# A change to a kernel

A Trainium2 kernel in raw Bass. Each change is traced through the code before it is run; then its result is given, and at the end why.

## The inputs

From the reference program:

~~~python
kernel_name = 'mk_adj_preln_d2_adj_r2_85e8ca'
~~~

The reference program's inputs, by name, type and shape:

~~~text
x: float32 [32, 256, 256]
adj: float32 [32, 256, 256]
L0_gnn_W: float32 [256, 512]
L1_gnn_W1: float32 [512, 256]
L1_gnn_b1: float32 [512]
L1_gnn_gamma: float32 [512]
L1_gnn_beta: float32 [512]
L1_gnn_W2: float32 [256, 512]
L1_gnn_b2: float32 [256]
~~~

## The kernel

This version passes the check below. Parts that the changes do not touch are left out, as marked.

~~~python
from contextlib import ExitStack
import concourse.bass as bass
from concourse import mybir
ALU = mybir.AluOpType
ACT = mybir.ActivationFunctionType
F32 = mybir.dt.float32
F32R = mybir.dt.float32r
P = 128
EPS_LN = 1e-5
EPS_DEG = 1e-6
TINY = 1.1754944e-38
class Graph:
    def __init__(self, round_, off, total):
        self.round, self.off, self.total = round_, off, total
        self.slot, self.slot4 = off % 2, off % 4
        self.last = isinstance(round_, int) and off == total - 1
        self.exists = not isinstance(round_, int) or 0 <= off < total
    def plus(self, n):
        return Graph(self.round, self.off + n, self.total)
    def index(self):
        return self.round * 4 + self.off
    def count(self, per, part=None):
        return self.round * (4 * per) + (per * self.off + (per if part is None else part))
    def dma_count(self):
        return self.round * 32 + 16 * (self.off // 2 + 1)
    def spread_count(self):
        return self.round * 32 + 16 * ((self.off - 1) // 2)
    def x_count(self):
        return self.round * 16 + 16 * (self.off // 4 + 1)
def gnn_two_layers_kernel(nc, x, xT, adjT, WabT, W1T, b1, gamma, beta, W2T, b2, out):
    B, N, F = x.shape
    O2 = WabT.shape[1]
    HID = W1T.shape[1]
    NC, HC = N // P, HID // P
# ... lines 35 to 39 left out
    with ExitStack() as ctx:
        def sb(name, shape, dt=F32):
            return ctx.enter_context(nc.sbuf_tensor(name, shape, dt))
        def sem(name):
            return ctx.enter_context(nc.semaphore(name))
# ... lines 45 to 82 left out
        HT = sb("HT", [P, NC, N], F32R)
        cnt, cnt1, Be, Be_lo = (sb(n, [P, NC]) for n in ("cnt", "cnt1", "Be", "Be_lo"))
        Be_hi = sb("Be_hi", [P, NC], F32R)
        B_hi, B_lo = sb("B_hi", [P, NC, N + 2], F32R), sb("B_lo", [P, NC, N + 2], F32R)
        A_hi = [sb(f"A_hi{i}", [P, NC, N], F32R) for i in range(4)]
        A_lo = [sb(f"A_lo{i}", [P, NC, N], F32R) for i in range(4)]
        D, Drec = sb("D", [P, NC]), sb("Drec", [P, NC])
        Dn = [sb(f"Dn{i}", [P, NC]) for i in range(4)]
        uT_hi, uT_lo = sb("uT_hi", [P, NC, N], F32R), sb("uT_lo", [P, NC, N], F32R)
        g = sb("g", [P, NC, HID])
        gsum, nmean3, var3 = (sb(n, [P, NC]) for n in ("gsum", "nmean3", "var3"))
        squares = sb("squares", [P, NC, HID])
        ve3, rstd3 = sb("ve3", [P, NC]), sb("rstd3", [P, NC])
        stats3, mv3 = sb("stats3", [P, NC, 6]), sb("mv3", [P, NC, 2])
        ve_last, rstd_last_s = sb("ve_last", [P, NC]), sb("rstd_last", [P, NC])
        gT_hi, gT_lo = sb("gT_hi", [P, NC, HC, P], F32R), sb("gT_lo", [P, NC, HC, P], F32R)
        q = sb("q", [P, NC, F])
        q_hi, q_lo = sb("q_hi", [P, NC, F], F32R), sb("q_lo", [P, NC, F], F32R)
        y = [sb(f"y{i}", [P, NC, F]) for i in range(2)]
        bank = [ctx.enter_context(nc.psum_tensor(f"bank{i}", [P, 512], F32)) for i in range(8)]
        def chunks(t):
            return t[:, :].rearrange("p (c n) -> p c n", c=NC)
        ps_R = [bank[1], bank[2]]
        ps_A = [bank[4], bank[7]]
        ps_gT = [bank[c][:, :].rearrange("p (o n) -> p o n", o=HC) for c in (0, 1)]
        ps_q = [bank[7], bank[6]]
        ps_mean, ps_cb = bank[6][:, 0:F], bank[7][:, 0:F]
        ps_mean1 = [bank[i][:, 0:N] for i in (6, 0, 6)]
        def z_T(g):
            return zT if isinstance(g.round, int) and g.off < 3 else chunks(bank[3])
        def ps_QV(g):
            return [bank[3], bank[5]] if isinstance(g.round, int) and g.off == 1 else [bank[2], bank[3]]
        def ps_uT(g):
            return chunks(bank[3] if g.last else bank[0])
        def ps_w1(g):
            return [bank[4], bank[2]] if g.last else [bank[5], bank[6]]
        def ps_y(g):
            if not isinstance(g.round, int) or g.off < B - 3:
                return [bank[5][:, 0:F], bank[5][:, F:2 * F]]
            return [bank[i][:, 0:F] for i in ((5, 2), (5, 3), (4, 2))[g.off - (B - 3)]]
        w1_loaded, w2_loaded, rows_loaded, y_last_stored = map(sem, ("w1_loaded", "w2_loaded", "rows_loaded", "y_last_stored"))
        wab_loaded = [sem(f"wab_loaded{i}") for i in range(NC)]
        mean_stored = [sem(f"mean_stored{i}") for i in range(2)]
        mean_spread = [sem(f"mean_spread{i}") for i in range(2)]
        x_loaded = [sem(f"x_loaded{i}") for i in range(4)]
        xT_loaded = [sem(f"xT_loaded{i}") for i in range(2)]
        adj_loaded = [sem(f"adj_loaded{i}") for i in range(2)]
        y_stored = [sem(f"y_stored{i}") for i in range(2)]
        names = ("const_zeroed const_ready "
                 "wab_hi_ready wab_ready w1_hi_ready w1_ready w2_scaled w2_sums_ready w2_centred cb_summed cb_ready w2_mean_ready w2g_ready stats3_ready mv3_ready ve_last_ready rstd_last_ready y_last_ready y_last_done w2_hi_ready w2_ready "
                 "mean1_ready QV_ready R_ready A_ready uT_ready w1out_ready gT_ready q_ready y_ready "
                 "adj_hi_ready QV_copied uT_hi_ready B_hi_ready g_ready hT_hi_ready gT_hi_ready A_hi_ready "
                 "h2_ready q_hi_ready "
                 "V_lo_ready stats1_ready mv1_ready uT_lo_ready HT_ready cnt1_ready Be_ready Be_hi_ready Be_lo_ready y_done conv1_ready "
                 "B_lo_ready nmean3_ready var3_ready deg_ready rdeg_ready agg_ready gT_lo_ready x1_ready "
                 "stats2_ready mv2_ready hT_lo_ready A_lo_ready Drec_ready Dn_ready h2_hi_ready qf_ready "
                 "adj_lo_ready w_lo_ready ve1_ready rstd1_ready zT_ready ve3_ready rstd3_ready ve2_ready rstd2_ready "
                 "norm2_ready x1b_ready h2_lo_ready q_lo_ready ypart_ready").split()
        s = {n: sem(n) for n in names}
        (const_zeroed, const_ready,
         wab_hi_ready, wab_ready, w1_hi_ready, w1_ready, w2_scaled, w2_sums_ready, w2_centred, cb_summed, cb_ready, w2_mean_ready, w2g_ready, stats3_ready, mv3_ready, ve_last_ready, rstd_last_ready, y_last_ready, y_last_done, w2_hi_ready, w2_ready,
         mean1_ready, QV_ready, R_ready, A_ready, uT_ready, w1out_ready, gT_ready, q_ready, y_ready,
         adj_hi_ready, QV_copied, uT_hi_ready, B_hi_ready, g_ready, hT_hi_ready, gT_hi_ready, A_hi_ready,
         h2_ready, q_hi_ready,
         V_lo_ready, stats1_ready, mv1_ready, uT_lo_ready, HT_ready, cnt1_ready, Be_ready, Be_hi_ready, Be_lo_ready, y_done, conv1_ready,
         B_lo_ready, nmean3_ready, var3_ready, deg_ready, rdeg_ready, agg_ready, gT_lo_ready, x1_ready,
         stats2_ready, mv2_ready, hT_lo_ready, A_lo_ready, Drec_ready, Dn_ready, h2_hi_ready, qf_ready,
         adj_lo_ready, w_lo_ready, ve1_ready, rstd1_ready, zT_ready, ve3_ready, rstd3_ready, ve2_ready, rstd2_ready,
         norm2_ready, x1b_ready, h2_lo_ready, q_lo_ready, ypart_ready) = (s[n] for n in names)
        LOOP_FROM, LOOP_ROUNDS = 1, (B - 5) // 4
        def run(eng, step, fill, drain):
            for part in fill:
                part()
            with eng.Fori(0, LOOP_ROUNDS) as r:
                for j in range(4):
                    step(Graph(r, LOOP_FROM + j, B))
            for b in range(LOOP_FROM + 4 * LOOP_ROUNDS, B - 2):
                step(Graph(0, b, B))
            drain()
        g0, g1, g2, g3, g4 = (Graph(0, k, B) for k in range(5))
        z0, z1, z2 = (Graph(0, B - 3 + k, B) for k in range(3))
        block = ctx.enter_context(nc.Block())
        @block.sync
        def _(sp):
            def load_x(g):
                if g.plus(-4).exists:
                    sp.wait_ge(x1_ready, g.plus(-4).count(1))
                sp.dma_start(x_s[g.slot4][:, :, :], x_v[g.index()]).then_inc(x_loaded[g.slot4], 16)
            def load_xT(g):
                if g.plus(-2).exists:
                    sp.wait_ge(zT_ready, g.plus(-2).count(1))
                sp.dma_start(xT_s[g.slot][:, :, :], xT_v[g.index()]).then_inc(xT_loaded[g.slot], 16)
            def load_adj(g):
                if g.plus(-2).exists:
                    sp.wait_ge(w_lo_ready, g.plus(-2).count(1))
                sp.dma_start(adjT_s[g.slot][:, :, :], adjT_v[g.index()]).then_inc(adj_loaded[g.slot], 16)
            def store_means(g):
                sp.wait_ge(mv1_ready, g.count(1))
                sp.dma_start(mean_row[g.slot][:, :], mv1[g.slot][:, :, 0],
                             allow_slow_non_contiguous=True).then_inc(mean_stored[g.slot], 16)
            def spread_means(g):
                sp.wait_ge(mean_stored[g.slot], g.spread_count())
                sp.dma_start(mean_bc[g.slot][:, :],
                             mean_row[g.slot][:, :].unsqueeze(1).to_broadcast([1, P, N])).then_inc(mean_spread[g.slot], 16)
            def store_y(g):
                sp.wait_ge(y_done, g.count(1))
                sp.dma_start(out_v[g.index()], y[g.slot][:, :, :]).then_inc(y_stored[g.slot], 16)
            def step(b):
                done, far, next_ = b.plus(-1), b.plus(3), b.plus(4)
                if next_.exists:
                    load_x(next_)
                if far.exists:
                    load_xT(far)
                    load_adj(far)
                    spread_means(far)
                if done.exists:
                    store_y(done)
                if next_.exists:
                    store_means(next_)
# ... lines 202 to 222 left out
            def drain():
                store_y(z0)
                store_y(z1)
                for c in range(NC):
                    sp.wait_ge(y_last_done, c + 1)
                    sp.dma_start(out_v[z2.index()][:, c, :], y[z2.slot][:, c, :]).then_inc(y_last_stored, 16)
                for g in (z0, z1):
                    sp.wait_ge(y_stored[g.slot], g.dma_count())
                sp.wait_ge(y_last_stored, 16 * NC)
            run(sp, step, [fill, lambda: step(g0)], drain)
        @block.gpsimd
        def _(pool):
# ... lines 235 to 248 left out
            def w1_low():
                pool.wait_ge(w1_hi_ready, 1)
                for k in range(NC):
                    for o in range(2):
                        cols = slice(o * F, (o + 1) * F)
                        i = pool.tensor_tensor(W1_lo[:, k, cols], W1T_raw[:, k, cols], W1_hi[:, k, cols].bitcast(F32),
                                               ALU.subtract)
                i.then_inc(w1_ready, 1)
            def gamma_mean():
                pool.wait_ge(w2_loaded, 48)
                pool.tensor_tensor(gamma_n[:, :], gamma_s[:, :], per_hidden[:, 0:HC], ALU.mult).then_inc(w2_scaled, 1)
            def w2_centre(o):
                pool.tensor_tensor(W2c[:, o, :], W2g[:, o, :], w2_mean[:, :], ALU.subtract).then_inc(w2_centred, 1)
            def w2_low():
                pool.wait_ge(w2_hi_ready, 1)
                for o in range(HC):
                    i = pool.tensor_tensor(W2_lo[:, o, :], W2c[:, o, :], W2_hi[:, o, :].bitcast(F32), ALU.subtract)
                i.then_inc(w2_ready, 1)
            def B_low_first():
                pool.wait_ge(Be_lo_ready, 1)
                pool.tensor_tensor(B_lo[:, :, 0:N], HT[:, :, :].bitcast(F32),
                                   Be_lo[:, :].unsqueeze(2).to_broadcast([P, NC, N]), ALU.mult).then_inc(B_lo_ready, NC)
            def q_low(g):
                for c in range(NC):
                    pool.wait_ge(q_hi_ready, g.count(NC, c + 1))
                    pool.tensor_tensor(q_lo[:, c, :], q[:, c, :], q_hi[:, c, :].bitcast(F32),
                                       ALU.subtract).then_inc(q_lo_ready, 1)
            def norm2(g):
                pool.wait_ge(mv2_ready, g.count(1))
                pool.tensor_tensor(ve2[:, :], mv2[:, :, 1], eps_ln[:, :], ALU.add)
                pool.tensor_tensor(nm2[:, :], mv2[:, :, 0], neg_one[:, :], ALU.mult).then_inc(ve2_ready, 1)
                pool.wait_ge(ve2_ready, g.count(1))
                pool.tensor_tensor(rstd2[:, :], ve2[:, :], neg_half[:, :], ALU.pow).then_inc(rstd2_ready, 1)
                pool.wait_ge(rstd2_ready, g.count(1))
                pool.tensor_tensor(nmr2[:, :], nm2[:, :], rstd2[:, :], ALU.mult).then_inc(norm2_ready, 1)
            def adj_low(g):
                pool.wait_ge(adj_hi_ready, g.count(1))
                pool.tensor_tensor(adj_lo[:, :, :], adjT_s[g.slot][:, :, :], adj_hi[:, :, :].bitcast(F32),
                                   ALU.subtract).then_inc(adj_lo_ready, 1)
            def h2_low(g):
                pool.wait_ge(h2_hi_ready, g.count(1))
                pool.tensor_tensor(h2_lo[:, :, :], h2[:, :, :], h2_hi[:, :, :].bitcast(F32),
                                   ALU.subtract).then_inc(h2_lo_ready, 1)
            def rstd_1(g):
                if g.plus(-1).exists:
                    pool.wait_ge(rstd1_ready, g.plus(-1).count(1))
                pool.wait_ge(mv1_ready, g.count(1))
                pool.tensor_tensor(ve1[:, :], mv1[g.slot][:, :, 1], eps_ln[:, :], ALU.add).then_inc(ve1_ready, 1)
                pool.wait_ge(ve1_ready, g.count(1))
                if g.plus(-2).exists:
                    pool.wait_ge(V_lo_ready, g.plus(-2).count(NC))
                pool.tensor_tensor(rstd1[g.slot][:, :], ve1[:, :], neg_half[:, :], ALU.pow).then_inc(rstd1_ready, 1)
            def rstd_3(g):
                pool.wait_ge(var3_ready, g.count(1))
                pool.tensor_tensor(ve3[:, :], var3[:, :], eps_ln[:, :], ALU.add).then_inc(ve3_ready, 1)
                pool.wait_ge(ve3_ready, g.count(1))
                pool.tensor_tensor(rstd3[:, :], ve3[:, :], neg_half[:, :], ALU.pow).then_inc(rstd3_ready, 1)
            def w_low(g):
                pool.wait_ge(B_hi_ready, g.count(1))
                pool.tensor_tensor(B_lo[:, :, N:N + 1], adjT_s[g.slot][:, :, 0:1],
                                   B_hi[:, :, N:N + 1].bitcast(F32), ALU.subtract).then_inc(w_lo_ready, 1)
            def x1_b2(g):
                pool.wait_ge(x1_ready, g.count(1))
                if g.plus(-2).exists:
                    pool.wait_ge(y_stored[g.slot], g.plus(-2).dma_count())
                pool.tensor_tensor(y[g.slot][:, :, :], x1[:, :, :], b2_bc[:, :, :],
                                   ALU.add).then_inc(x1b_ready, 1)
            def y_part(g):
                pool.wait_ge(x1b_ready, g.count(1))
                pool.wait_ge(h2_ready, g.count(1))
                pool.tensor_tensor(y[g.slot][:, :, :], y[g.slot][:, :, :], h2[:, :, :],
                                   ALU.add).then_inc(ypart_ready, 1)
# ... lines 321 to 339 left out
            def fill():
# ... lines 341 to 350 left out
                rstd_1(g2)
                pool.wait_ge(w2g_ready, 1)
                pool.wait_ge(w2_mean_ready, 1)
                pool.wait_ge(h2_lo_ready, 1)
                w2_centre(0)
# ... lines 356 to 370 left out
            def rstd_last(c):
                pool.wait_ge(mv3_ready, c + 1)
                pool.tensor_tensor(ve_last[:, c:c + 1], mv3[:, c, 1:2], eps_ln[:, c:c + 1], ALU.add).then_inc(ve_last_ready, 1)
                pool.wait_ge(ve_last_ready, c + 1)
                pool.tensor_tensor(rstd_last_s[:, c:c + 1], ve_last[:, c:c + 1], neg_half[:, c:c + 1],
                                   ALU.pow).then_inc(rstd_last_ready, 1)
            def drain():
                q_low(z0)
                norm2(z2)
                rstd_3(z1)
                q_low(z1)
                x1_b2(z2)
                y_part(z2)
                rstd_last(0)
                rstd_last(1)
            run(pool, step, [fill], drain)
        @block.scalar
        def _(act):
            def wab_high(k):
                act.wait_ge(wab_loaded[k], 16)
                act.activation(Wab_hi[:, k, :], WabT_raw[:, k, :], ACT.Copy).then_inc(wab_hi_ready, 1)
            def w1_high():
                act.wait_ge(w1_loaded, 16)
                act.activation(W1_hi[:, :, :], W1T_raw[:, :, :], ACT.Copy).then_inc(w1_hi_ready, 1)
            def mean_copy():
                act.wait_ge(w2_sums_ready, 1)
                act.activation(w2_mean[:, :], ps_mean, ACT.Copy).then_inc(w2_mean_ready, 1)
            def w2_scale():
                for o in range(HC):
                    i = act.activation(W2g[:, o, :], W2T_raw[:, o, :], ACT.Copy, scale=gamma_s[:, o:o + 1])
                i.then_inc(w2g_ready, 1)
            def w2_high():
                act.wait_ge(w2_centred, HC)
                act.activation(W2_hi[:, :, :], W2c[:, :, :], ACT.Copy).then_inc(w2_hi_ready, 1)
            def cb_copy():
                act.wait_ge(cb_summed, 1)
                act.activation(cb_bc[:, :], ps_cb, ACT.Copy).then_inc(cb_ready, 1)
            def V_high(g, c):
                act.wait_ge(rstd1_ready, g.count(1))
                act.wait_ge(QV_ready, g.count(NC, c + 1))
                act.activation(V_hi[:, c, 0:F], ps_QV(g)[c][:, F:2 * F], ACT.Copy,
                               scale=rstd1[g.slot][:, c:c + 1])
            def Q_copy(g, c):
                if isinstance(g.round, int) and g.off == 1:
                    act.wait_ge(agg_ready, g0.count(1))
                act.activation(Q1[:, c, :], ps_QV(g)[c][:, 0:F], ACT.Copy,
                               scale=rstd1[g.slot][:, c:c + 1]).then_inc(QV_copied, 1)
            def A_high(g, c):
                act.wait_ge(A_ready, g.count(NC, c + 1))
                act.activation(A_hi[g.slot4][:, c, :], ps_A[c][:, 0:N], ACT.Copy).then_inc(A_hi_ready, 1)
            def gT_high(g, c):
                act.wait_ge(gT_ready, g.count(NC, c + 1))
                act.activation(gT_hi[:, c, :, :], ps_gT[c], ACT.Copy).then_inc(gT_hi_ready, 1)
            def uT_high(g):
                act.wait_ge(uT_ready, g.count(1))
                act.activation(uT_hi[:, :, :], ps_uT(g), ACT.Copy).then_inc(uT_hi_ready, 1)
            def q_high(g, c):
                act.wait_ge(qf_ready, g.count(NC, c + 1))
                act.activation(q_hi[:, c, :], q[:, c, :], ACT.Copy).then_inc(q_hi_ready, 1)
            def hT_high(g):
                act.wait_ge(zT_ready, g.count(1))
                act.activation(hT_hi[g.slot][:, :, :], z_T(g)[:, :, :], ACT.Relu).then_inc(hT_hi_ready, 1)
            def relu_g(g_, c):
                act.wait_ge(conv1_ready, g_.count(NC, c + 1))
                act.activation(g[:, c, :], g[:, c, :], ACT.Relu, accum_out=gsum[:, c:c + 1]).then_inc(g_ready, 1)
            def adj_high(g):
                act.wait_ge(adj_loaded[g.slot], g.dma_count())
                if g.plus(-1).exists:
                    act.wait_ge(R_ready, g.plus(-1).count(NC))
                act.activation(adj_hi[:, :, :], adjT_s[g.slot][:, :, :], ACT.Copy).then_inc(adj_hi_ready, 1)
            def mean_3(g):
                act.wait_ge(g_ready, g.count(NC))
                act.activation(nmean3[:, :], gsum[:, :], ACT.Copy,
                               scale=-(HID ** -1.5)).then_inc(nmean3_ready, 1)
            def h_2(g):
                act.wait_ge(norm2_ready, g.count(1))
                for c in range(NC):
                    i = act.activation(h2[:, c, :], x1[:, c, :], ACT.Relu, scale=rstd2[:, c:c + 1],
                                       bias=nmr2[:, c:c + 1])
                i.then_inc(h2_ready, 1)
            def h2_high(g):
                act.wait_ge(h2_ready, g.count(1))
                act.activation(h2_hi[:, :, :], h2[:, :, :], ACT.Copy).then_inc(h2_hi_ready, 1)
            def squares_3(g_):
                act.wait_ge(nmean3_ready, g_.count(1))
                for c in range(NC):
                    i = act.activation(squares[:, c, :], g[:, c, :], ACT.Square, scale=HID ** -0.5,
                                       bias=nmean3[:, c:c + 1], accum_out=var3[:, c:c + 1])
                i.then_inc(var3_ready, 1)
            def Be_high(g):
                act.wait_ge(Be_ready, g.count(1))
                act.activation(Be_hi[:, :], Be[:, :], ACT.Copy).then_inc(Be_hi_ready, 1)
            def B_high(g):
                act.wait_ge(Be_ready, g.count(1))
                if g.plus(-1).exists:
                    act.wait_ge(A_ready, g.plus(-1).count(NC))
                act.activation(B_hi[:, :, N:N + 1], adjT_s[g.slot][:, :, 0:1], ACT.Copy)
                for c in range(NC):
                    i = act.activation(B_hi[:, c, 0:N], HT[:, c, :].bitcast(F32), ACT.Copy, scale=Be[:, c:c + 1])
                i.then_inc(B_hi_ready, 1)
            def B_low(g):
                act.wait_ge(Be_lo_ready, g.count(1))
                for c in range(NC):
                    act.activation(B_lo[:, c, 0:N], HT[:, c, :].bitcast(F32), ACT.Copy,
                                   scale=Be_lo[:, c:c + 1]).then_inc(B_lo_ready, 1)
            def step(b):
# ... lines 477 to 489 left out
            def round_from_adj(b):
# ... lines 491 to 493 left out
                if b.exists:
                    for c in range(NC):
                        relu_g(b, c)
                if b.exists:
                    gT_high(b, 0)
                if first.exists:
                    A_high(first, 1)
                if b.exists:
                    gT_high(b, 1)
                    mean_3(b)
                if first.exists:
# ... lines 505 to 540 left out
                Q_copy(g1, 1)
                cb_copy()
                B_high(g1)
                uT_high(g0)
                hT_high(g2)
                w2_high()
                A_high(g1, 0)
                round_from_adj(g0)
            def drain():
                uT_high(z1)
                B_low(z2)
                q_high(z0, 0)
                q_high(z0, 1)
                relu_g(z1, 0)
                A_high(z2, 0)
                relu_g(z1, 1)
                A_high(z2, 1)
                gT_high(z1, 0)
                h_2(z2)
                h2_high(z2)
                gT_high(z1, 1)
                mean_3(z1)
                squares_3(z1)
                uT_high(z2)
                q_high(z1, 0)
                q_high(z1, 1)
                relu_g(z2, 0)
                relu_g(z2, 1)
                gT_high(z2, 0)
                gT_high(z2, 1)
                q_high(z2, 0)
                q_high(z2, 1)
            run(act, step, [fill], drain)
        @block.vector
        def _(dve):
            def wab_low(k):
                dve.wait_ge(wab_hi_ready, k + 1)
                dve.tensor_tensor(Wab_lo[:, k, :], WabT_raw[:, k, :], Wab_hi[:, k, :].bitcast(F32),
                                  ALU.subtract).then_inc(wab_ready, 1)
            def low_half(ready, count, out_, whole, hi, lo_ready):
                dve.wait_ge(ready, count)
                dve.tensor_tensor(out_, whole, hi.bitcast(F32), ALU.subtract).then_inc(lo_ready, 1)
            def V_low(g, c):
                dve.wait_ge(QV_copied, g.count(NC, c + 1))
                dve.scalar_tensor_tensor(out=V_lo[:, c, :], in0=ps_QV(g)[c][:, F:2 * F],
                                         scalar=rstd1[g.slot][:, c:c + 1], in1=V_hi[:, c, 0:F].bitcast(F32),
                                         op0=ALU.mult, op1=ALU.subtract).then_inc(V_lo_ready, 1)
            def final_q(g, c):
                dve.wait_ge(q_ready, g.count(NC, c + 1))
                dve.scalar_tensor_tensor(out=q[:, c, :], in0=ps_q[c][:, 0:F], scalar=rstd3[:, c:c + 1],
                                         in1=cb_bc[:, :], op0=ALU.mult, op1=ALU.add).then_inc(qf_ready, 1)
            def conv1(g_, c):
                dve.wait_ge(w1out_ready, g_.count(NC, c + 1))
                dve.scalar_tensor_tensor(out=g[:, c, :], in0=ps_w1(g_)[c][:, :], scalar=Dn[g_.slot4][:, c:c + 1],
                                         in1=b1_bc[:, :], op0=ALU.mult, op1=ALU.add).then_inc(conv1_ready, 1)
            def A_low(g, c):
                dve.wait_ge(A_hi_ready, g.count(NC, c + 1))
                dve.tensor_scalar(D[:, c:c + 1], ps_A[c][:, N:N + 1], TINY, None, ALU.max)
                dve.tensor_tensor(A_lo[g.slot4][:, c, :], ps_A[c][:, 0:N],
                                  A_hi[g.slot4][:, c, :].bitcast(F32), ALU.subtract).then_inc(A_lo_ready, 1)
            def D_rec(g):
                dve.wait_ge(A_lo_ready, g.count(NC))
                dve.reciprocal(Drec[:, :], D[:, :]).then_inc(Drec_ready, 1)
            def D_n(g):
                dve.wait_ge(Drec_ready, g.count(1))
                dve.scalar_tensor_tensor(out=Dn[g.slot4][:, :], in0=D[:, :], scalar=TINY, in1=Drec[:, :],
                                         op0=ALU.is_gt, op1=ALU.mult).then_inc(Dn_ready, 1)
            def hT_low(g):
                dve.wait_ge(hT_hi_ready, g.count(1))
                dve.scalar_tensor_tensor(out=hT_lo[g.slot][:, :, :], in0=z_T(g)[:, :, :], scalar=0.0,
                                         in1=hT_hi[g.slot][:, :, :].bitcast(F32), op0=ALU.max,
                                         op1=ALU.subtract).then_inc(hT_lo_ready, 1)
            def by_chunk(t):
                return t[:, :, :].rearrange("p f (c n) -> p f c n", c=NC)
            def node_row(t):
                return t[:, :].rearrange("p (n c) -> p c n", c=NC)
            def centre_xT(g):
                first_three = isinstance(g.round, int) and g.off < 3
                dve.wait_ge(xT_loaded[g.slot], g.dma_count())
                if first_three:
                    dve.wait_ge(mean1_ready, g.count(1))
                else:
                    dve.wait_ge(mean_spread[g.slot], g.spread_count())
                if g.plus(-1).exists:
# ... lines 625 to 634 left out
            def stats_1(g):
                if g.plus(-2).exists:
                    dve.wait_ge(rstd1_ready, g.plus(-2).count(1))
                dve.wait_ge(x_loaded[g.slot4], g.x_count())
                for c in range(NC):
                    i = dve.bn_stats(stats1[:, c, :], x_s[g.slot4][:, c, :])
                i.then_inc(stats1_ready, 1)
                dve.wait_ge(stats1_ready, g.count(1))
            def aggr_1(g):
                for c in range(NC):
                    i = dve.bn_aggr(mv1[g.slot][:, c, :], stats1[:, c, :])
                i.then_inc(mv1_ready, 1)
            def degrees(g):
                for c in range(NC):
                    dve.wait_ge(R_ready, g.count(NC, c + 1))
                    i = dve.tensor_scalar(deg[:, c:c + 1], ps_R[c][:, F:F + 1], EPS_DEG, None, ALU.max)
                i.then_inc(deg_ready, 1)
            def deg_rec(g):
                dve.wait_ge(deg_ready, g.count(1))
                dve.reciprocal(rdeg[:, :], deg[:, :]).then_inc(rdeg_ready, 1)
            def aggregate(g):
                dve.wait_ge(rdeg_ready, g.count(1))
                for c in range(NC):
                    i = dve.scalar_tensor_tensor(out=ps_R[c][:, 0:F], in0=ps_R[c][:, 0:F], scalar=rdeg[:, c:c + 1],
                                                 in1=Q1[:, c, :], op0=ALU.mult, op1=ALU.add)
                i.then_inc(agg_ready, 1)
            def residual(g):
                dve.wait_ge(agg_ready, g.count(1))
                if g.plus(-1).exists:
                    dve.wait_ge(x1b_ready, g.plus(-1).count(1))
                for c in range(NC):
                    i = dve.scalar_tensor_tensor(out=x1[:, c, :], in0=ps_R[c][:, 0:F], scalar=0.0,
                                                 in1=x_s[g.slot4][:, c, :], op0=ALU.max, op1=ALU.add)
                i.then_inc(x1_ready, 1)
            def stats_2(g):
                dve.wait_ge(x1_ready, g.count(1))
                for c in range(NC):
                    i = dve.bn_stats(stats2[:, c, :], x1[:, c, :])
                i.then_inc(stats2_ready, 1)
            def aggr_2(g):
                for c in range(NC):
                    i = dve.bn_aggr(mv2[:, c, :], stats2[:, c, :])
                i.then_inc(mv2_ready, 1)
            def H_T(g):
                dve.wait_ge(adj_loaded[g.slot], g.dma_count())
                if g.plus(-1).exists:
                    dve.wait_ge(A_ready, g.plus(-1).count(NC))
                for c in range(NC):
                    i = dve.tensor_scalar(HT[:, c, :], adjT_s[g.slot][:, c, :], 0.0, None, ALU.not_equal,
                                          ALU.add, accum_out=cnt[:, c:c + 1])
                i.then_inc(HT_ready, 1)
            def count_1(g):
                dve.wait_ge(HT_ready, g.count(1))
                dve.tensor_scalar(cnt1[:, :], cnt[:, :], 1.0, None, ALU.max).then_inc(cnt1_ready, 1)
            def B_e(g):
                dve.wait_ge(cnt1_ready, g.count(1))
                dve.reciprocal(Be[:, :], cnt1[:, :]).then_inc(Be_ready, 1)
            def Be_high(g):
                dve.wait_ge(Be_ready, g.count(1))
                dve.tensor_copy(Be_hi[:, :], Be[:, :]).then_inc(Be_hi_ready, 1)
            def Be_low(g):
                low_half(Be_hi_ready, g.count(1), Be_lo[:, :], Be[:, :], Be_hi[:, :], Be_lo_ready)
            def B_low(g):
                dve.wait_ge(Be_lo_ready, g.count(1))
                for c in range(NC):
                    dve.tensor_scalar(B_lo[:, c, 0:N], HT[:, c, :].bitcast(F32), Be_lo[:, c:c + 1], None,
                                      ALU.mult).then_inc(B_lo_ready, 1)
            def gT_low(g, c):
                low_half(gT_hi_ready, g.count(NC, c + 1), gT_lo[:, c, :, :], ps_gT[c], gT_hi[:, c, :, :], gT_lo_ready)
            def uT_low(g):
                low_half(uT_hi_ready, g.count(1), uT_lo[:, :, :], ps_uT(g), uT_hi[:, :, :], uT_lo_ready)
            def h2_low(g):
                low_half(h2_hi_ready, g.count(1), h2_lo[:, :, :], h2[:, :, :], h2_hi[:, :, :], h2_lo_ready)
            def final_y(g):
                dve.wait_ge(y_ready, g.count(1))
                dve.wait_ge(ypart_ready, g.count(1))
                for c in range(NC):
                    i = dve.scalar_tensor_tensor(out=y[g.slot][:, c, :], in0=ps_y(g)[c],
                                                 scalar=Dn[g.slot4][:, c:c + 1], in1=y[g.slot][:, c, :],
                                                 op0=ALU.mult, op1=ALU.add)
                i.then_inc(y_done, 1)
            def step(b):
                done, first, ahead, next_ = b.plus(-1), b.plus(1), b.plus(2), b.plus(4)
# ... lines 718 to 732 left out
                if b.exists:
                    dve.wait_ge(Dn_ready, b.count(1))
                    conv1(b, 0)
                if ahead.exists:
                    hT_low(ahead)
                if b.exists:
                    conv1(b, 1)
                if first.exists:
                    residual(first)
# ... lines 742 to 749 left out
                if b.exists:
                    gT_low(b, 0)
                if first.exists:
                    A_low(first, 1)
                if done.exists:
                    final_y(done)
                if b.exists:
                    gT_low(b, 1)
                if ahead.exists:
                    B_e(ahead)
# ... lines 760 to 772 left out
            def fill():
# ... lines 774 to 820 left out
                dve.wait_ge(Dn_ready, 1)
                conv1(g0, 0)
                hT_low(g2)
                conv1(g0, 1)
                residual(g1)
                stats_2(g1)
# ... lines 827 to 830 left out
                count_1(g2)
                gT_low(g0, 0)
                A_low(g1, 1)
                gT_low(g0, 1)
                B_e(g2)
                stats_1(g4)
# ... lines 837 to 839 left out
                V_low(g2, 0)
                D_n(g1)
                Be_low(g2)
                V_low(g2, 1)
            def stats_3(c):
                dve.wait_ge(g_ready, z2.count(NC, c + 1))
                dve.bn_stats(stats3[:, c, :], g[:, c, :]).then_inc(stats3_ready, 1)
            def aggr_3(c):
                dve.bn_aggr(mv3[:, c, :], stats3[:, c, :]).then_inc(mv3_ready, 1)
            def final_q_last(c):
                dve.wait_ge(rstd_last_ready, c + 1)
                dve.wait_ge(q_ready, z2.count(NC, c + 1))
                dve.scalar_tensor_tensor(out=q[:, c, :], in0=ps_q[c][:, 0:F], scalar=rstd_last_s[:, c:c + 1],
                                         in1=cb_bc[:, :], op0=ALU.mult, op1=ALU.add).then_inc(qf_ready, 1)
            def q_low(c):
                low_half(q_hi_ready, z2.count(NC, c + 1), q_lo[:, c, :], q[:, c, :], q_hi[:, c, :], q_lo_ready)
            def final_y_last(c):
                dve.wait_ge(y_last_ready, c + 1)
                dve.wait_ge(ypart_ready, z2.count(1))
                dve.scalar_tensor_tensor(out=y[z2.slot][:, c, :], in0=ps_y(z2)[c], scalar=Dn[z2.slot4][:, c:c + 1],
                                         in1=y[z2.slot][:, c, :], op0=ALU.mult, op1=ALU.add).then_inc(y_last_done, 1)
            def drain():
                uT_low(z1)
                degrees(z2)
                dve.wait_ge(rstd3_ready, z0.count(1))
                final_q(z0, 0)
                deg_rec(z2)
                final_q(z0, 1)
                aggregate(z2)
                dve.wait_ge(Dn_ready, z1.count(1))
                conv1(z1, 0)
                residual(z2)
                stats_2(z2)
                dve.wait_ge(stats2_ready, z2.count(1))
                aggr_2(z2)
                conv1(z1, 1)
                A_low(z2, 0)
                A_low(z2, 1)
                D_rec(z2)
                gT_low(z1, 0)
                D_n(z2)
                h2_low(z2)
                gT_low(z1, 1)
                final_y(z0)
                uT_low(z2)
                dve.wait_ge(rstd3_ready, z1.count(1))
                final_q(z1, 0)
                final_q(z1, 1)
                dve.wait_ge(Dn_ready, z2.count(1))
                conv1(z2, 0)
                conv1(z2, 1)
                stats_3(0)
                dve.wait_ge(stats3_ready, 1)
                gT_low(z2, 0)
                aggr_3(0)
                stats_3(1)
                dve.wait_ge(stats3_ready, 2)
                gT_low(z2, 1)
                aggr_3(1)
                final_y(z1)
                final_q_last(0)
                q_low(0)
                final_q_last(1)
                q_low(1)
                final_y_last(0)
                final_y_last(1)
            run(dve, step, [fill], drain)
        @block.tensor
        def _(pe):
            def product(out_, pairs):
                for n, (lhsT, rhs) in enumerate(pairs):
                    i = pe.matmul(out_[:, 0:rhs.shape[-1]], lhsT, rhs, start=n == 0, stop=n == len(pairs) - 1)
                return i
            def three(lhs_hi, lhs_lo, rhs_hi, rhs_lo):
                return [pair for k in range(NC)
                        for pair in ((lhs_hi(k), rhs_hi(k)), (lhs_hi(k), rhs_lo(k)), (lhs_lo(k), rhs_hi(k)))]
            def part(c):
                return slice(c * P, (c + 1) * P)
            def w2_sums():
                pe.wait_ge(w2_scaled, 1)
                product(ps_mean, [(gamma_n[:, o:o + 1].to_broadcast([P, P]), W2T_raw[:, o, :])
                                  for o in range(HC)]).then_inc(w2_sums_ready, 1)
            def cb_sum():
                pe.wait_ge(A_lo_ready, g0.count(NC))
                product(ps_cb, [(beta_s[:, o:o + 1].to_broadcast([P, P]), W2T_raw[:, o, :])
                                for o in range(HC)]).then_inc(cb_summed, 1)
            def warm_up(n):
                for _ in range(n):
                    pe.transpose(bank[7][:, 0:P], ones[:, :], ident[:, :])
            def mean_row(g):
                pe.wait_ge(mv1_ready, g.count(1))
                if g.off == 2:
                    pe.wait_ge(w2_mean_ready, 1)
                for c in range(NC):
                    i = pe.transpose(ps_mean1[g.off][:, part(c)], mv1[g.slot][:, c, 0:1].to_broadcast([P, P]),
                                     ident[:, :])
                i.then_inc(mean1_ready, 1)
            def uT(g):
                pe.wait_ge(h2_lo_ready, g.count(1))
                pe.wait_ge(A_lo_ready, g.count(NC))
                for f in range(NC):
                    i = product(ps_uT(g)[:, f, :], three(
                        lambda k: h2_hi[:, k, part(f)], lambda k: h2_lo[:, k, part(f)],
                        lambda k: A_hi[g.slot4][:, k, :], lambda k: A_lo[g.slot4][:, k, :]))
                i.then_inc(uT_ready, 1)
            def R(g):
                pe.wait_ge(V_lo_ready, g.count(NC))
                pe.wait_ge(adj_lo_ready, g.count(1))
                for c in range(NC):
                    product(ps_R[c], three(
                        lambda k: adj_hi[:, k, part(c)], lambda k: adj_lo[:, k, part(c)],
                        lambda k: V_hi[:, k, :], lambda k: V_lo[:, k, :])).then_inc(R_ready, 1)
            def A(g, c):
                if c == 0:
                    pe.wait_ge(B_hi_ready, g.count(1))
                elif isinstance(g.round, int) and g.off == 1:
                    pe.wait_ge(cb_ready, 1)
                for e in range(NC):
                    pe.matmul(ps_A[c][:, 0:N + 2], HT[:, e, part(c)], B_hi[:, e, :], start=e == 0, stop=False)
                for e in range(NC):
                    if c == 0:
                        if e == 0:
                            pe.wait_ge(w_lo_ready, g.count(1))
                        pe.wait_ge(B_lo_ready, g.count(NC, e + 1))
                    i = pe.matmul(ps_A[c][:, 0:N + 2], HT[:, e, part(c)], B_lo[:, e, :], start=False, stop=e == NC - 1)
                i.then_inc(A_ready, 1)
            def hidden(g):
                pe.wait_ge(uT_lo_ready, g.count(1))
                if not g.plus(-1).exists:
                    pe.wait_ge(w1_ready, 1)
                for c in range(NC):
                    if c == 1:
                        if not g.plus(-1).exists:
                            pe.wait_ge(zT_ready, g2.count(1))
                        elif g.last:
                            pe.wait_ge(y_done, z0.count(1))
                        else:
                            pe.wait_ge(qf_ready, g.plus(-1).count(NC))
                    product(ps_w1(g)[c], three(
                        lambda f: uT_hi[:, f, part(c)], lambda f: uT_lo[:, f, part(c)],
                        lambda f: W1_hi[:, f, :], lambda f: W1_lo[:, f, :])).then_inc(w1out_ready, 1)
            def y_out(g):
                pe.wait_ge(q_lo_ready, g.count(NC))
                if g.plus(1).exists:
                    pe.wait_ge(conv1_ready, g.plus(1).count(NC, 1))
                for c in range(NC):
                    i = product(ps_y(g)[c], three(
                        lambda k: A_hi[g.slot4][:, k, part(c)], lambda k: A_lo[g.slot4][:, k, part(c)],
                        lambda k: q_hi[:, k, :], lambda k: q_lo[:, k, :]))
                i.then_inc(y_ready, 1)
            def g_transposed(g_, c):
                pe.wait_ge(g_ready, g_.count(NC, c + 1))
                if g_.plus(1).exists and c == 1:
                    pe.wait_ge(x1_ready, g_.plus(1).count(1))
                for o in range(HC):
                    i = pe.transpose(ps_gT[c][:, o, :], g[:, c, part(o)], ident[:, :])
                i.then_inc(gT_ready, 1)
            def y_half(g, k):
                pe.wait_ge(q_lo_ready, g.count(NC, k + 1))
                for c in range(NC):
                    pairs = [(A_hi[g.slot4][:, k, part(c)], q_hi[:, k, :]), (A_hi[g.slot4][:, k, part(c)], q_lo[:, k, :]),
                             (A_lo[g.slot4][:, k, part(c)], q_hi[:, k, :])]
                    for n, (lhsT, rhs) in enumerate(pairs):
                        i = pe.matmul(ps_y(g)[c], lhsT, rhs, start=k == 0 and n == 0, stop=k == 1 and n == 2)
                    if k == 1 and g.last:
                        i.then_inc(y_last_ready, 1)
                if k == 1 and not g.last:
                    i.then_inc(y_ready, 1)
            def QV(g):
                pe.wait_ge(hT_lo_ready, g.count(1))
                if not g.plus(-1).exists:
                    pe.wait_ge(wab_ready, NC)
                if g.plus(-1).exists and not (isinstance(g.round, int) and g.off == 1):
                    pe.wait_ge(x1_ready, g.plus(-1).count(1))
                for c in range(NC):
                    product(ps_QV(g)[c], three(
                        lambda f: hT_hi[g.slot][:, f, part(c)], lambda f: hT_lo[g.slot][:, f, part(c)],
                        lambda f: Wab_hi[:, f, :], lambda f: Wab_lo[:, f, :])).then_inc(QV_ready, 1)
            def q_raw(g, c):
                if c == 0:
                    if not g.plus(-1).exists:
                        pe.wait_ge(w2_ready, 1)
                    if g.plus(1).exists:
                        pe.wait_ge(A_lo_ready, g.plus(1).count(NC))
                    else:
                        pe.wait_ge(qf_ready, z1.count(NC))
                pe.wait_ge(gT_lo_ready, g.count(NC, c + 1))
                product(ps_q[c], [
                    pair for o in range(HC) for pair in (
                        (gT_hi[:, c, o, :], W2_hi[:, o, :]), (gT_hi[:, c, o, :], W2_lo[:, o, :]),
                        (gT_lo[:, c, o, :], W2_hi[:, o, :]))]).then_inc(q_ready, 1)
            def round_from_R(b):
                done, first, ahead = b.plus(-1), b.plus(1), b.plus(2)
# ... lines 1033 to 1041 left out
                if b.exists:
                    for c in range(NC):
                        g_transposed(b, c)
                if ahead.exists:
                    QV(ahead)
# ... lines 1047 to 1049 left out
            def step(b):
                uT(b)
                round_from_R(b)
# ... lines 1053 to 1063 left out
                QV(g1)
                mean_row(g2)
                cb_sum()
                uT(g0)
                round_from_R(g0)
            def drain():
                uT(z1)
                R(z2)
                A(z2, 0)
                hidden(z1)
                A(z2, 1)
                pe.wait_ge(conv1_ready, z1.count(NC, 1))
                pe.wait_ge(x1_ready, z2.count(1))
                y_half(z0, 0)
                g_transposed(z1, 0)
                g_transposed(z1, 1)
                y_half(z0, 1)
                q_raw(z1, 0)
                uT(z2)
                q_raw(z1, 1)
                hidden(z2)
                y_half(z1, 0)
                g_transposed(z2, 0)
                y_half(z1, 1)
                g_transposed(z2, 1)
                q_raw(z2, 0)
                q_raw(z2, 1)
                y_half(z2, 0)
                y_half(z2, 1)
            run(pe, step, [fill], drain)
def kernel(x, adj, L0_gnn_W, L1_gnn_W1, L1_gnn_b1, L1_gnn_gamma, L1_gnn_beta, L1_gnn_W2, L1_gnn_b2):
    import numpy as np
    import concourse.bacc as bacc
    from concourse.bass_utils import run_bass_kernel_spmd
    x = np.ascontiguousarray(x)
    F = x.shape[2]
    W = np.asarray(L0_gnn_W)
    arrays = {
        "x": x,
        "xT": np.ascontiguousarray(np.transpose(x, (0, 2, 1))),
        "adjT": np.ascontiguousarray(np.transpose(np.asarray(adj), (0, 2, 1))),
        "WabT": np.ascontiguousarray(W.reshape(W.shape[0], 2, F).transpose(2, 1, 0).reshape(F, -1)),
        "W1T": np.ascontiguousarray(np.asarray(L1_gnn_W1).T),
# ... lines 1107 to 1113 left out
    args = [nc.dram_tensor(n, a.shape, mybir.dt.from_np(a.dtype), kind="ExternalInput").ap()
            for n, a in arrays.items()]
    args.append(nc.dram_tensor("out", x.shape, F32, kind="ExternalOutput").ap())
# ... lines 1117 to 1120 left out
~~~

## The check

Each version is built for the chip and then run in the instruction-level simulator with its race detector on. The run must end, and the outputs must be finite and agree with the reference within bounds. A version can fail by a data race, a semaphore race, a deadlock, NaN or inf, wrong values, a read of memory that it has not written, or a refusal by the build. The simulator fills memory that was never written with NaN and refuses most reads of bytes that still belong to an earlier tile. The race detector takes semaphore waits and drains, with what follows from them, as order. Queue order serves between TensorE's matmuls and transposes, except in the row-tile case below; on another engine it does not order a compute instruction's write after an earlier compute instruction's read, whatever the distance. It also counts as data races, when nothing orders them, two engines on one PSUM bank and 32-partition quadrant, reads included; two matmuls from different row tiles of one tiling mode into one bank and quadrant; and two Pool instructions in which different Q7 cores both read or both write the same 16 partitions, the cores being counted from each operand's start partition. A wait on an engine's compute instruction covers its earlier compute instructions. Most reads of SBUF or PSUM bytes last written under another tensor's name are refused, padding included.

## Change 1, to the kernel above

~~~diff
--- before.py
+++ after.py
@@ -98,6 +98,7 @@
         gT_hi, gT_lo = sb("gT_hi", [P, NC, HC, P], F32R), sb("gT_lo", [P, NC, HC, P], F32R)
         q = sb("q", [P, NC, F])
         q_hi, q_lo = sb("q_hi", [P, NC, F], F32R), sb("q_lo", [P, NC, F], F32R)
+        q_last_hi, q_last_lo = sb("q_last_hi", [P, NC, F], F32R), sb("q_last_lo", [P, NC, F], F32R)
         y = [sb(f"y{i}", [P, NC, F]) for i in range(2)]
         bank = [ctx.enter_context(nc.psum_tensor(f"bank{i}", [P, 512], F32)) for i in range(8)]
         def chunks(t):
@@ -129,7 +130,7 @@
         adj_loaded = [sem(f"adj_loaded{i}") for i in range(2)]
         y_stored = [sem(f"y_stored{i}") for i in range(2)]
         names = ("const_zeroed const_ready "
-                 "wab_hi_ready wab_ready w1_hi_ready w1_ready w2_scaled w2_sums_ready w2_centred cb_summed cb_ready w2_mean_ready w2g_ready stats3_ready mv3_ready ve_last_ready rstd_last_ready y_last_ready y_last_done w2_hi_ready w2_ready "
+                 "wab_hi_ready wab_ready w1_hi_ready w1_ready w2_scaled w2_sums_ready w2_centred cb_summed cb_ready w2_mean_ready w2g_ready stats3_ready mv3_ready ve_last_ready rstd_last_ready gT_last_hi_ready y_last_ready y_last_done w2_hi_ready w2_ready "
                  "mean1_ready QV_ready R_ready A_ready uT_ready w1out_ready gT_ready q_ready y_ready "
                  "adj_hi_ready QV_copied uT_hi_ready B_hi_ready g_ready hT_hi_ready gT_hi_ready A_hi_ready "
                  "h2_ready q_hi_ready "
@@ -140,7 +141,7 @@
                  "norm2_ready x1b_ready h2_lo_ready q_lo_ready ypart_ready").split()
         s = {n: sem(n) for n in names}
         (const_zeroed, const_ready,
-         wab_hi_ready, wab_ready, w1_hi_ready, w1_ready, w2_scaled, w2_sums_ready, w2_centred, cb_summed, cb_ready, w2_mean_ready, w2g_ready, stats3_ready, mv3_ready, ve_last_ready, rstd_last_ready, y_last_ready, y_last_done, w2_hi_ready, w2_ready,
+         wab_hi_ready, wab_ready, w1_hi_ready, w1_ready, w2_scaled, w2_sums_ready, w2_centred, cb_summed, cb_ready, w2_mean_ready, w2g_ready, stats3_ready, mv3_ready, ve_last_ready, rstd_last_ready, gT_last_hi_ready, y_last_ready, y_last_done, w2_hi_ready, w2_ready,
          mean1_ready, QV_ready, R_ready, A_ready, uT_ready, w1out_ready, gT_ready, q_ready, y_ready,
          adj_hi_ready, QV_copied, uT_hi_ready, B_hi_ready, g_ready, hT_hi_ready, gT_hi_ready, A_hi_ready,
          h2_ready, q_hi_ready,
@@ -426,7 +427,7 @@
                 act.activation(uT_hi[:, :, :], ps_uT(g), ACT.Copy).then_inc(uT_hi_ready, 1)
             def q_high(g, c):
                 act.wait_ge(qf_ready, g.count(NC, c + 1))
-                act.activation(q_hi[:, c, :], q[:, c, :], ACT.Copy).then_inc(q_hi_ready, 1)
+                act.activation((q_last_hi if g.last else q_hi)[:, c, :], q[:, c, :], ACT.Copy).then_inc(q_hi_ready, 1)
             def hT_high(g):
                 act.wait_ge(zT_ready, g.count(1))
                 act.activation(hT_hi[g.slot][:, :, :], z_T(g)[:, :, :], ACT.Relu).then_inc(hT_hi_ready, 1)
@@ -553,9 +554,9 @@
                 q_high(z0, 1)
                 relu_g(z1, 0)
                 A_high(z2, 0)
-                relu_g(z1, 1)
                 A_high(z2, 1)
                 gT_high(z1, 0)
+                relu_g(z1, 1)
                 h_2(z2)
                 h2_high(z2)
                 gT_high(z1, 1)
@@ -566,7 +567,6 @@
                 q_high(z1, 1)
                 relu_g(z2, 0)
                 relu_g(z2, 1)
-                gT_high(z2, 0)
                 gT_high(z2, 1)
                 q_high(z2, 0)
                 q_high(z2, 1)
@@ -699,6 +699,10 @@
                 for c in range(NC):
                     dve.tensor_scalar(B_lo[:, c, 0:N], HT[:, c, :].bitcast(F32), Be_lo[:, c:c + 1], None,
                                       ALU.mult).then_inc(B_lo_ready, 1)
+            def gT_halves_last():
+                dve.wait_ge(gT_ready, z2.count(NC, 1))
+                dve.tensor_copy(gT_hi[:, 0, :, :], ps_gT[0]).then_inc(gT_last_hi_ready, 1)
+                low_half(gT_last_hi_ready, 1, gT_lo[:, 0, :, :], ps_gT[0], gT_hi[:, 0, :, :], gT_lo_ready)
             def gT_low(g, c):
                 low_half(gT_hi_ready, g.count(NC, c + 1), gT_lo[:, c, :, :], ps_gT[c], gT_hi[:, c, :, :], gT_lo_ready)
             def uT_low(g):
@@ -852,7 +856,7 @@
                 dve.scalar_tensor_tensor(out=q[:, c, :], in0=ps_q[c][:, 0:F], scalar=rstd_last_s[:, c:c + 1],
                                          in1=cb_bc[:, :], op0=ALU.mult, op1=ALU.add).then_inc(qf_ready, 1)
             def q_low(c):
-                low_half(q_hi_ready, z2.count(NC, c + 1), q_lo[:, c, :], q[:, c, :], q_hi[:, c, :], q_lo_ready)
+                low_half(q_hi_ready, z2.count(NC, c + 1), q_last_lo[:, c, :], q[:, c, :], q_last_hi[:, c, :], q_lo_ready)
             def final_y_last(c):
                 dve.wait_ge(y_last_ready, c + 1)
                 dve.wait_ge(ypart_ready, z2.count(1))
@@ -888,19 +892,19 @@
                 dve.wait_ge(Dn_ready, z2.count(1))
                 conv1(z2, 0)
                 conv1(z2, 1)
+                gT_halves_last()
                 stats_3(0)
                 dve.wait_ge(stats3_ready, 1)
-                gT_low(z2, 0)
                 aggr_3(0)
+                low_half(gT_hi_ready, z2.count(NC, 1), gT_lo[:, 1, :, :], ps_gT[1], gT_hi[:, 1, :, :], gT_lo_ready)
                 stats_3(1)
                 dve.wait_ge(stats3_ready, 2)
-                gT_low(z2, 1)
                 aggr_3(1)
-                final_y(z1)
                 final_q_last(0)
                 q_low(0)
                 final_q_last(1)
                 q_low(1)
+                final_y(z1)
                 final_y_last(0)
                 final_y_last(1)
             run(dve, step, [fill], drain)
@@ -996,9 +1000,10 @@
                 i.then_inc(gT_ready, 1)
             def y_half(g, k):
                 pe.wait_ge(q_lo_ready, g.count(NC, k + 1))
-                for c in range(NC):
-                    pairs = [(A_hi[g.slot4][:, k, part(c)], q_hi[:, k, :]), (A_hi[g.slot4][:, k, part(c)], q_lo[:, k, :]),
-                             (A_lo[g.slot4][:, k, part(c)], q_hi[:, k, :])]
+                hi, lo = (q_last_hi, q_last_lo) if g.last else (q_hi, q_lo)
+                for c in range(NC):
+                    pairs = [(A_hi[g.slot4][:, k, part(c)], hi[:, k, :]), (A_hi[g.slot4][:, k, part(c)], lo[:, k, :]),
+                             (A_lo[g.slot4][:, k, part(c)], hi[:, k, :])]
                     for n, (lhsT, rhs) in enumerate(pairs):
                         i = pe.matmul(ps_y(g)[c], lhsT, rhs, start=k == 0 and n == 0, stop=k == 1 and n == 2)
                     if k == 1 and g.last:
@@ -1076,18 +1081,18 @@
                 pe.wait_ge(x1_ready, z2.count(1))
                 y_half(z0, 0)
                 g_transposed(z1, 0)
+                y_half(z0, 1)
                 g_transposed(z1, 1)
-                y_half(z0, 1)
                 q_raw(z1, 0)
                 uT(z2)
                 q_raw(z1, 1)
                 hidden(z2)
+                g_transposed(z2, 0)
                 y_half(z1, 0)
-                g_transposed(z2, 0)
-                y_half(z1, 1)
                 g_transposed(z2, 1)
                 q_raw(z2, 0)
                 q_raw(z2, 1)
+                y_half(z1, 1)
                 y_half(z2, 0)
                 y_half(z2, 1)
             run(pe, step, [fill], drain)
~~~

### Trace

1. The hunks, in order:
- New SBUF tensors `q_last_hi`, `q_last_lo`, `[P, NC, F]` F32R.
- New semaphore `gT_last_hi_ready`, in the name list and in the unpacking, at the same position.
- ACT `q_high` writes `q_last_hi` when `g.last`.
- ACT drain: `relu_g(z1, 1)` moves behind `A_high(z2, 1)` and `gT_high(z1, 0)`.
- ACT drain: `gT_high(z2, 0)` goes.
- DVE: new `gT_halves_last` (bank 0, `gT_hi[:, 0]`, `gT_lo[:, 0]`).
- DVE `q_low` uses the new pair.
- DVE drain: `gT_low(z2, c)` is replaced, and `final_y(z1)` moves behind `q_low(1)`.
- PE `y_half` chooses its pair by `g.last`.
- PE drain: `y_half(z0, 1)` goes before `g_transposed(z1, 1)`, `g_transposed(z2, 0)` before `y_half(z1, 0)`, `y_half(z1, 1)` after `q_raw(z2, 1)`.

2. Sizes. `b1_bc` meets a full 512-column bank, and `ps_gT` splits 512 into HC pieces of P, so HID = 512 and HC = 4. `F:2 * F` in one bank with NC = 2 chunks gives F = 256. The new tensors cost 4 KiB per partition. The printed buffers from `HT` on come to about 54 KiB. The earlier tensors are left out, so the total cannot be formed; the growth is small against 208 KiB.

3. New names. `g.last` needs an int round and `off == total - 1`, which is z2 only. `q_last_hi[:, c]` is written by ACT `q_high(z2, c)`. DVE `q_low(c)` reads it after `q_hi_ready` at 2(B-1)+c+1 and writes `q_last_lo[:, c]`. PE `y_half(z2, k)` waits `q_lo_ready` at 2(B-1)+k+1, a count only DVE's z2 increments can reach. All bytes are written first, under their own names.

4. `gT_hi_ready` loses an increment. For z2 only `gT_high(z2, 1)` adds one, to 2(B-1)+1. The new wait is `low_half(gT_hi_ready, z2.count(NC, 1), gT_lo[:, 1, :, :], ...)`, exactly that value. No remaining wait asks for 2(B-1)+2. The value means chunk 1 here, and chunk 1 is what it reads.

5. `gT_halves_last`. It waits `gT_ready` at 2(B-1)+1, given by `g_transposed(z2, 0)`, copies bank 0 into `gT_hi[:, 0]`, waits for its own semaphore, then subtracts. The self-wait is needed: the Trainium skill's VectorE page says the DRAIN does not make a same-engine read after write safe. Legality: VectorE may read PSUM, the copy has one PSUM input, and the subtract has one PSUM and one SBUF input. F32R output from a DVE copy already occurs in `Be_high`. Shapes are [P, 4, 128] on both sides.

6. Can `gT_hi[:, 0]` or `gT_lo[:, 0]` be overwritten while z1's data is still read? PE reads them in `q_raw(z1, 0)`, before `g_transposed(z2, 0)`, so the `gT_ready` wait covers it. DVE's own earlier read in `gT_low(z1, 0)` raised `gT_lo_ready`, awaited by that `q_raw`. Ordered through PE and back. For chunk 1, `gT_high(z2, 1)` waits `gT_ready` at 2(B-1)+2, behind `q_raw(z1, 1)`; DVE's write of `gT_lo[:, 1]` follows ACT's signal. `q_raw(z2, c)` waits `gT_lo_ready` at 2(B-1)+c+1 and so inherits DVE's copy for chunk 0 and ACT's for chunk 1.

7. Bank 0. ACT's read in `gT_high(z1, 0)` and DVE's in `gT_low(z1, 0)` precede `q_raw(z1, 0)`, hence the transpose. Afterwards only DVE reads bank 0, while ACT reads bank 1. DVE reads bank 1 only after ACT's increment. No collision.

8. PE order and open groups. z0's y is in banks 5 and 2; only the bank 0 transpose falls between its halves. z1's y is in banks 5 and 3; between its halves come bank 1, then banks 7 and 6 from `q_raw(z2, c)`. No `start` touches an open group's bank. `y_half(z1, 0)` still follows `hidden(z2)`, which awaited `uT_lo_ready` (bank 3 read out) and `y_done` of z0 (banks 5 and 2 read out). Banks 7 and 6 are freed by `pe.wait_ge(qf_ready, z1.count(NC))`.

9. `y_half(z1, 1)` now runs late and reads `q_hi[:, 1]`, `q_lo[:, 1]`. Does z2 overwrite them? No: z2 writes the new pair. But `q` itself is still shared: `final_q_last(1)` writes `q[:, 1]`, which Pool's `q_low(z1)` reads. PE has awaited only `q_lo_ready` at 2(B-2)+1 before `q_raw(z2, 1)`, so `q_ready` does not order chunk 1. The other wait does: `dve.wait_ge(rstd_last_ready, c + 1)`. Pool issues `rstd_last(0)` after `q_low(z1)`, and a wait on an engine's compute instruction covers its earlier compute instructions. Pool also awaited `q_hi_ready`, so ACT's read of `q[:, 1]` is covered too.

10. `q_lo_ready` has two incrementers. Can a z2 increment from DVE meet the wait for 2(B-2)+2 in `y_half(z1, 1)`? DVE's first z2 increment follows the `rstd_last_ready` wait, hence both Pool increments of z1. The sequence of increments is fixed, and the second Pool one always meets that wait. DVE may add more before PE arrives, since nothing makes DVE wait for `y_half(z1, 1)`; with a `>=` wait already met, the meaning is unchanged. The Trainium skill does not say more on this form.

11. z0 and z1 reuse of `q_hi`/`q_lo`. `q_high(z1, c)` waits `qf_ready`, from `final_q(z1, c)`, which awaits `q_ready`, from `q_raw(z1, c)`, issued after `y_half(z0, 1)`. Closed.

12. Deadlock, first half. ACT `gT_high(z1, 0)` now precedes `relu_g(z1, 1)`. It needs `g_transposed(z1, 0)`, which needs `relu_g(z1, 0)`, and `y_half(z0, 0)`, which needs `x1_ready` of z2, `conv1(z1, 0)` and `q_low(z0)`. On DVE `residual(z2)` precedes `conv1(z1, 1)`. None needs `relu_g(z1, 1)`. `y_half(z0, 1)` needs `q_low(z0)` and through it `q_high(z0, 1)`, earlier on ACT. `g_transposed(z1, 1)` then gets `relu_g(z1, 1)`, whose `conv1(z1, 1)` precedes all DVE waits on ACT's z1 transposes. `A_low(z2, c)` gets its `A_high` sooner.

13. Deadlock, second half. `gT_halves_last` comes after both `conv1(z2, c)`, so `relu_g(z2, 0)` and the transpose can proceed. The chunk 1 subtract needs `gT_high(z2, 1)`, hence `y_half(z1, 0)`, hence Pool's `q_low(z1)`, which follows `final_q(z1, c)` already issued by DVE. `final_q_last(0)` needs `q_raw(z2, 0)` and `rstd_last(0)`; Pool's earlier `x1_b2(z2)` awaits only z0's store. `y_half(z1, 1)` then serves `final_y(z1)`, and SP stores z1 before z2's chunks. No cycle.

14. Moved `final_y(z1)`. It reads banks 5 and 3, while PE may already write banks 4 and 2 for z2. PE's write there awaits DVE's `q_low`, behind both `conv1(z2, c)` reads. The y slots of z1 and z2 differ, and `Dn` slots differ. `aggr_3(c)` still has the `stats3_ready` wait before it. Values are unchanged.

15. Forecast: no fault was found. Omitted parts of `round_from_R`, `round_from_adj` and `step` precede the drain and are not altered. The riskiest new access is DVE's overwrite of `q[:, 1]` before `y_half(z1, 1)`, closed by the `rstd_last_ready` wait behind Pool's `q_low(z1)`. The remaining doubt is the two-engine `q_lo_ready` in step 10, ordered by the same wait. The version should pass.

Verdict before the run: it passes the check (chance of passing: 84 in 100).

### Result

The version passed the check. It also gave the right result on a Trainium2 chip.

## Why change 1 passed

A near version failed with a semaphore race:

~~~text
SemaphoreRace: Activation (I-1402) increments semaphore 156:gT_hi_ready from 63 to 64 and is not ordered after DVE (I-2402)'s wait for it >= 63, which can be met by DVE (I-2400) (incremented it to 63) and also by this update: on hardware the wait may pass after either.
~~~

From that version to this one (the hunks that bear on the fault; 6 others are left out):

~~~diff
--- before.py
+++ after.py
@@ -130,5 +131,5 @@
         y_stored = [sem(f"y_stored{i}") for i in range(2)]
         names = ("const_zeroed const_ready "
-                 "wab_hi_ready wab_ready w1_hi_ready w1_ready w2_scaled w2_sums_ready w2_centred cb_summed cb_ready w2_mean_ready w2g_ready stats3_ready mv3_ready ve_last_ready rstd_last_ready y_last_ready y_last_done w2_hi_ready w2_ready "
+                 "wab_hi_ready wab_ready w1_hi_ready w1_ready w2_scaled w2_sums_ready w2_centred cb_summed cb_ready w2_mean_ready w2g_ready stats3_ready mv3_ready ve_last_ready rstd_last_ready gT_last_hi_ready y_last_ready y_last_done w2_hi_ready w2_ready "
                  "mean1_ready QV_ready R_ready A_ready uT_ready w1out_ready gT_ready q_ready y_ready "
                  "adj_hi_ready QV_copied uT_hi_ready B_hi_ready g_ready hT_hi_ready gT_hi_ready A_hi_ready "
@@ -141,5 +142,5 @@
         s = {n: sem(n) for n in names}
         (const_zeroed, const_ready,
-         wab_hi_ready, wab_ready, w1_hi_ready, w1_ready, w2_scaled, w2_sums_ready, w2_centred, cb_summed, cb_ready, w2_mean_ready, w2g_ready, stats3_ready, mv3_ready, ve_last_ready, rstd_last_ready, y_last_ready, y_last_done, w2_hi_ready, w2_ready,
+         wab_hi_ready, wab_ready, w1_hi_ready, w1_ready, w2_scaled, w2_sums_ready, w2_centred, cb_summed, cb_ready, w2_mean_ready, w2g_ready, stats3_ready, mv3_ready, ve_last_ready, rstd_last_ready, gT_last_hi_ready, y_last_ready, y_last_done, w2_hi_ready, w2_ready,
          mean1_ready, QV_ready, R_ready, A_ready, uT_ready, w1out_ready, gT_ready, q_ready, y_ready,
          adj_hi_ready, QV_copied, uT_hi_ready, B_hi_ready, g_ready, hT_hi_ready, gT_hi_ready, A_hi_ready,
@@ -699,7 +700,8 @@
                     dve.tensor_scalar(B_lo[:, c, 0:N], HT[:, c, :].bitcast(F32), Be_lo[:, c:c + 1], None,
                                       ALU.mult).then_inc(B_lo_ready, 1)
-            def gT_high(g, c):
-                dve.wait_ge(gT_ready, g.count(NC, c + 1))
-                dve.tensor_copy(gT_hi[:, c, :, :], ps_gT[c]).then_inc(gT_hi_ready, 1)
+            def gT_halves_last():
+                dve.wait_ge(gT_ready, z2.count(NC, 1))
+                dve.tensor_copy(gT_hi[:, 0, :, :], ps_gT[0]).then_inc(gT_last_hi_ready, 1)
+                low_half(gT_last_hi_ready, 1, gT_lo[:, 0, :, :], ps_gT[0], gT_hi[:, 0, :, :], gT_lo_ready)
             def gT_low(g, c):
                 low_half(gT_hi_ready, g.count(NC, c + 1), gT_lo[:, c, :, :], ps_gT[c], gT_hi[:, c, :, :], gT_lo_ready)
@@ -891,10 +893,9 @@
                 conv1(z2, 0)
                 conv1(z2, 1)
-                gT_high(z2, 0)
-                gT_low(z2, 0)
+                gT_halves_last()
                 stats_3(0)
                 dve.wait_ge(stats3_ready, 1)
                 aggr_3(0)
-                gT_low(z2, 1)
+                low_half(gT_hi_ready, z2.count(NC, 1), gT_lo[:, 1, :, :], ps_gT[1], gT_hi[:, 1, :, :], gT_lo_ready)
                 stats_3(1)
                 dve.wait_ge(stats3_ready, 2)
~~~

The easiest place to break is the last graph's `gT_hi` handoff, where chunk 0 moves to DVE and chunk 1 stays on ACT. `gT_halves_last` signals its copy on `gT_last_hi_ready` and waits for that at 1. So `gT_hi_ready` keeps ACT as its only incrementer, and `low_half(gT_hi_ready, z2.count(NC, 1), gT_lo[:, 1, :, :], ...)` can be met only by `gT_high(z2, 1)`.

The near version let DVE's `gT_high(z2, 0)` and ACT's `gT_high(z2, 1)` both increment `gT_hi_ready`. The message has DVE (I-2400) bring it to 63, DVE (I-2402) wait for 63, and Activation (I-1402) bring it to 64, unordered after that wait. With 63 = 2(B-1)+1 these are likely DVE's copy, the wait in `gT_low(z2, 0)`, and ACT's chunk 1 copy. Had ACT come first, the wait could pass before DVE's copy had landed. The VectorE page says the DRAIN does not make a same-engine read after write safe, so that wait matters. The deciding rule, from the message: where one increment can meet a wait, a second that is ordered neither after that wait nor after that increment must not be able to meet it too.

`q_lo_ready` also has two incrementers, but DVE's z2 increments follow `dve.wait_ge(rstd_last_ready, c + 1)`, which Pool signals after `q_low(z1)`.

The trace in hindsight. The forecast was right. Steps 4 and 5 decided it: one remaining increment of `gT_hi_ready`, and DVE's copy on its own semaphore. They did not state the danger of sharing; step 10 applied that reasoning to `q_lo_ready` only.

Step 2 is false in "about 54 KiB": with its own sizes the printed buffers from `HT` on make 53,488 bytes, 52.2 KiB, without the new pair and 57,584 bytes, 56.2 KiB, with it. Step 13 is false in "awaits only z0's store": `x1_b2` also has `pool.wait_ge(x1_ready, g.count(1))`, met by `residual(z2)` long before, so its conclusion stands. Step 12 is false for chunk 0 in "`A_low(z2, c)` gets its `A_high` sooner": `A_high(z2, 0)` keeps its place behind `relu_g(z1, 0)`, and only `A_high(z2, 1)` moves ahead of `relu_g(z1, 1)`; no deadlock follows from that.

The pass settles step 10's doubt about `q_lo_ready` for the checker, and the unseen space total of step 2.

To carry over. When one chunk's producer moves to another engine, check whether its increment still shares a semaphore with the other chunk's producer; unless the two increments are ordered or every wait needs both, give the moved one its own semaphore and recount the remaining waits.
